# A change to a kernel

A Trainium2 kernel in Tile for eight cores. Each change is traced through the code before it is run; then its result is given, and at the end why.

## The inputs

From the reference program:

~~~python
kernel_name = 'mk_flamingo_gated_d1_seqx_r8_05314f'
~~~

The reference program's inputs, by name, type and shape, before any split over the cores:

~~~text
x: bfloat16 [8, 56, 128]
ctx_1024: bfloat16 [8, 1500, 128]
g_xattn: bfloat16 [1]
g_ffn: bfloat16 [1]
L0_xattn_w_q: bfloat16 [128, 1024]
L0_xattn_w_k: bfloat16 [128, 1024]
L0_xattn_w_v: bfloat16 [128, 1024]
L0_xattn_w_o: bfloat16 [1024, 128]
L0_ffn_router_w: bfloat16 [128, 14]
L0_ffn_rms_w: bfloat16 [14, 128]
L0_ffn_w1: bfloat16 [14, 128, 256]
L0_ffn_w2: bfloat16 [14, 256, 128]
L0_ffn_rms_w_s: bfloat16 [2, 128]
L0_ffn_w1_s: bfloat16 [2, 128, 256]
L0_ffn_w2_s: bfloat16 [2, 256, 128]
~~~

## The kernel

This version passes the check below.

~~~python
import concourse.bass as bass
import concourse.tile as tile
from concourse import mybir
F32 = mybir.dt.float32
BF16 = mybir.dt.bfloat16
ACT = mybir.ActivationFunctionType
ALU = mybir.AluOpType
AX = mybir.AxisListType
ET = mybir.EngineType
T = 56
D = 128
E_R = 14
E_S = 2
EPS_LN = 1e-5
EPS_RMS = 1.1920929e-07
EPS_GATE = 1e-9
def input_shard_spec():
    core = ("core_a", "core_b", "hbm")
    return {"x": (core, None, None), "ctx_1024": (core, None, None)}
def kernel(tc, ins, outs):
    nc = tc.nc
    with nc.allow_low_precision(reason="bf16 operands of matmuls"):
        with tc.sbuf_pool(name="sb", bufs=1) as sb, tc.psum_pool(name="ps", bufs=1) as ps:
            with tc.manual_schedule(engines={ET.PE, ET.Activation, ET.DVE, ET.SP}):
                _body(tc, nc, ins, outs[0], sb, ps)
def _body(tc, nc, ins, out, sb, ps):
    def st(shape, dt, name):
        return sb.tile(shape, dt, name=name)
    V, S, G, PE = nc.vector, nc.scalar, nc.gpsimd, nc.tensor
    x = st([T, D], BF16, "x")
    ctx = st([D, D], BF16, "ctx")
    wq = [st([D, 512], BF16, f"wq{c}") for c in range(2)]
    wk = [st([D, 512], BF16, f"wk{c}") for c in range(2)]
    wv = st([D, 1024], BF16, "wv")
    wo = st([D, 8, D], BF16, "wo")
    w1 = st([D, 16, 256], BF16, "w1")
    w2 = st([D, 16, 256], BF16, "w2")
    rw = st([D, E_R], BF16, "rw")
    W1, W2 = ins["L0_ffn_w1"], ins["L0_ffn_w2"]
    W1S, W2S = ins["L0_ffn_w1_s"], ins["L0_ffn_w2_s"]
    nc.sync.dma_start(out=x[:], in_=ins["x"][0, :, :])
    nc.sync.dma_start(out=ctx[:], in_=ins["ctx_1024"][0, 0:D, :])
    for c in range(2):
        cs = slice(512 * c, 512 * c + 512)
        nc.sync.dma_start(out=wk[c][:], in_=ins["L0_xattn_w_k"][:, cs])
        nc.sync.dma_start(out=wq[c][:], in_=ins["L0_xattn_w_q"][:, cs])
    nc.sync.dma_start(out=wv[:], in_=ins["L0_xattn_w_v"][:, :])
    for b in range(2):
        nc.sync.dma_start(out=wo[:, 4 * b:4 * b + 4],
                          in_=ins["L0_xattn_w_o"][512 * b:512 * b + 512, :].rearrange("(c p) d -> p c d", p=D))
    nc.sync.dma_start(out=rw[:], in_=ins["L0_ffn_router_w"][:, :])
    nc.sync.dma_start(out=w1[:, 0:2], in_=W1S[:, :, :].rearrange("e d f -> d e f"))
    nc.sync.dma_start(out=w1[:, 2:16], in_=W1[:, :, :].rearrange("e d f -> d e f"))
    nc.sync.dma_start(out=w2[:, 0:2], in_=W2S[:, :, :].rearrange("e (p c) d -> p e (c d)", c=2))
    for a in (0, 7):
        nc.sync.dma_start(out=w2[:, 2 + a:9 + a], in_=W2[a:a + 7, :, :].rearrange("e (p c) d -> p e (c d)", c=2))
    S.preload_act_table_set("natural_log_exp_and_others")
    identf = st([D, D], F32, "identf")
    mask = st([D, 2, 64], BF16, "mask")
    rmsw = st([D, D], BF16, "rmsw")
    gb = st([D, 2], BF16, "gb")
    ro = st([D, D], BF16, "ro")
    hg = [st([D, 8, T], BF16, f"hg{i}") for i in range(3)]
    hl = [st([D, 6, T], BF16, f"hl{i}") for i in range(2)]
    pn = [st([D, 6, T], BF16, f"pn{c}") for c in range(2)]
    V.memset(mask[:].rearrange("p a b -> p (a b)").bitcast(F32), 0.0)
    V.memset(rmsw[:].bitcast(F32), 0.0)
    with tc.manual_schedule(engines={ET.Pool}):
        G.memset(identf[:], 0.0)
        G.affine_select(out=identf[:], in_=identf[:], compare_op=ALU.not_equal, fill=1.0,
                        base=0, pattern=[[-1, D]], channel_multiplier=1)
        G.affine_select(out=mask[:], in_=mask[:], compare_op=ALU.is_ge, fill=-100.0,
                        base=0, pattern=[[0, 2], [-1, 64]], channel_multiplier=1)
        G.dma_start(out=gb[:, 0:1], in_=ins["g_xattn"][:].unsqueeze(0).to_broadcast([D, 1]))
        G.dma_start(out=gb[:, 1:2], in_=ins["g_ffn"][:].unsqueeze(0).to_broadcast([D, 1]))
        G.dma_start(out=rmsw[0:2, :], in_=ins["L0_ffn_rms_w_s"][:, :])
        G.dma_start(out=rmsw[2:16, :], in_=ins["L0_ffn_rms_w"][:, :])
        for t in pn:
            G.memset(t[:, 4:6, :], 0.0)
        G.memset(ro[:], 0.0)
        for t in hl:
            G.memset(t[:, 4:6, :], 0.0)
    warm = st([D, D], BF16, "warm")
    V.memset(warm[:].bitcast(F32), 0.0)
    def keep_warm(dst, n):
        for _ in range(n):
            PE.matmul(dst[:], warm[:], warm[:], start=True, stop=True)
    cst = st([T, 4], F32, "cst")
    e12 = EPS_LN * EPS_RMS / (1.0 + EPS_RMS)
    for j, v in enumerate((EPS_LN, e12, -0.5)):
        V.memset(cst[:, j:j + 1], v)
    eps1, eps12, mhalf = cst[:, 0:1], cst[:, 1:2], cst[:, 2:3]
    ones = st([D, 1], BF16, "ones")
    V.memset(ones[:], 1.0)
    e = [st([D, 5, T], BF16, f"e{c}") for c in range(2)]
    for t in e:
        V.memset(t[:, 4, 0:8], 1.0)
    kz = [st([D, 4, T], BF16, f"k{c}") for c in range(2)]
    vt = [st([D, 4, 64], BF16, f"vt{b}") for b in range(2)]
    i100 = st([D, 2, 64], BF16, "i100")
    i2 = st([D, T], BF16, "i2")
    r1 = st([D, 1], BF16, "r1")
    rb_ = st([D, 1], BF16, "r2b")
    xc = st([D, D], BF16, "xc")
    xc2 = st([D, D], BF16, "xc2")
    xct = st([D, D], BF16, "xct")
    me = st([D, E_R], BF16, "me")
    for t in (xc, r1, rb_, xc2, xct, me):
        V.memset(t[:], 0.0)
    ident = st([D, D], BF16, "ident")
    for t in vt:
        V.memset(t[:, :, T:64], 0.0)
    i56f = identf[0:T, 0:T]
    i56 = ident[0:T, 0:T]
    i8 = st([D, T], BF16, "i8")
    V.tensor_scalar(i100[:], identf[:, None, 0:64].to_broadcast([D, 2, 64]), 100.0, None, ALU.mult)
    V.tensor_copy(ident[:], identf[:])
    def stats(src, name):
        s6 = st([T, 6], F32, name + "6")
        mv = st([T, 2], F32, name + "mv")
        V.bn_stats(s6[:], src)
        if name == "s1":
            V.tensor_scalar(i8[:], identf[:, 0:T], 0.125, None, ALU.mult)
        V.bn_aggr(mv[:], s6[:])
        return mv
    def rsqrt(r, var, eps, name):
        l = st([T, 1], F32, name + "l")
        S.activation(l[:], var, ACT.Ln, bias=eps)
        S.activation(r, l[:], ACT.Exp, scale=-0.5)
    def mtile(shape, dt, name, bufs=2):
        return ps.tile(shape, dt, name=name, tag="m", bufs=bufs)
    sA = [ps.tile([D, 4, T], F32, name=f"s{c}", tag="s", bufs=2) for c in range(2)]
    sT = [ps.tile([D, 4, T], F32, name=f"st{c}", tag="t", bufs=2) for c in range(2)]
    def mask_s(c):
        PE.matmul(sA[c][:], i100[:].rearrange("p a b -> p (a b)"), mask[:, 0:1, 0:T].to_broadcast([D, 4, T]),
                  start=True, stop=False)
    def mask_t(c):
        PE.matmul(sT[c][:], mask[:].rearrange("q a k -> q (a k)"),
                  i100[:, 0:1, 0:T].to_broadcast([D, 4, T]), start=True, stop=False)
    mv1 = stats(x[:], "s1")
    V.tensor_tensor(i2[:], identf[:, 0:T], identf[:, 64:64 + T], ALU.add)
    V.tensor_scalar(xc[0:T], x[:], mv1[:, 0:1], None, ALU.subtract)
    fl0 = ps.tile([D, D], F32, name="fl0", tag="p", bufs=2)
    keep_warm(fl0, 9)
    mask_s(0)
    keep_warm(fl0, 4)
    ctp = mtile([D, T], F32, "ctp")
    PE.matmul(ctp[:], ctx[:], ident[:, 0:T], start=True, stop=True)
    rsqrt(r1[0:T], mv1[:, 1:2], eps1, "r1")
    ct = st([D, T], BF16, "ct")
    V.tensor_copy(ct[:], ctp[:])
    keep_warm(fl0, 3)
    xtp = mtile([D, T], F32, "xtp")
    PE.matmul(xtp[:], xc[:], ident[:, 0:T], start=True, stop=True)
    xt = st([D, T], BF16, "xt")
    V.tensor_copy(xt[:], xtp[:])
    mask_t(0)
    rbs = st([D, T], F32, "rbs")
    q = [st([D, 4, T], BF16, f"q{c}") for c in range(2)]
    def proj_k(c):
        kp = ps.tile([D, 4, T], F32, name=f"kp{c}", tag="p", bufs=2)
        for p in range(4):
            PE.matmul(kp[:, p, :], wk[c][:, p * D:(p + 1) * D], ct[:], start=True, stop=True)
        S.copy(kz[c][:], kp[:])
    def proj_q(c):
        qp = ps.tile([D, 4, T], F32, name=f"qp{c}", tag="p", bufs=2)
        for p in range(4):
            PE.matmul(qp[:, p, :], wq[c][:, p * D:(p + 1) * D], xt[:], start=True, stop=True)
        V.tensor_tensor(q[c][:], qp[:], rbs[:, None, :].to_broadcast([D, 4, T]), ALU.mult)
    lo_hi = (slice(0, 64), slice(64, 128))
    rows = (slice(0, T), slice(64, 64 + T))
    def scores(c):
        for p in range(4):
            for a in range(2):
                PE.matmul(sA[c][rows[a], p, :], q[c][lo_hi[a], p, :], kz[c][lo_hi[a], p, :],
                          start=False, stop=(p == 3))
    def scores_t(c):
        for p in range(4):
            for a in range(2):
                PE.matmul(sT[c][rows[a], p, :], kz[c][lo_hi[a], p, :], q[c][lo_hi[a], p, :],
                          start=False, stop=False)
    nm = [None] * 2
    def negmax(c):
        nm[c] = st([D, 4], BF16, f"nm{c}")
        V.tensor_reduce(nm[c][:], sA[c][:], axis=AX.X, op=ALU.max, negate=True)
    def add_max(c):
        for p in range(4):
            for a in range(2):
                PE.matmul(sT[c][rows[a], p, :], nm[c][rows[a], p:p + 1].to_broadcast([T, T]), i2[rows[a], :],
                          start=False, stop=(p == 3))
    def expo(c):
        S.activation(e[c][:, 0:4, :], sT[c][:], ACT.Exp)
    zr, rb = [None] * 2, [None] * 2
    def sums(c):
        z = mtile([D, 4], F32, f"z{c}")
        ef = e[c][:].rearrange("p a t -> p (a t)")
        for p in range(4):
            for a in range(2):
                PE.matmul(z[lo_hi[a], p:p + 1], ef[lo_hi[a], p * T:p * T + 64], ones[lo_hi[a], :],
                          start=True, stop=True)
        zr[c] = st([D, 4], BF16, f"zr{c}")
        V.reciprocal(zr[c][:], z[:])
    def spread(c):
        rb[c] = ps.tile([D, 4, T], F32, name=f"rb{c}", tag="t", bufs=2)
        for p in range(4):
            for a in range(2):
                PE.matmul(rb[c][lo_hi[a], p, :], zr[c][rows[a], p:p + 1].to_broadcast([T, 64]), i2[rows[a], :],
                          start=True, stop=True)
    def norm(c):
        V.tensor_tensor(pn[c][:, 0:4, :], e[c][:, 0:4, :], rb[c][:], ALU.mult)
    proj_k(0)
    rbp = mtile([D, T], F32, "rbp")
    PE.matmul(rbp[:], r1[:].to_broadcast([D, D]), i8[:], start=True, stop=True)
    V.tensor_copy(rbs[:], rbp[:])
    flm = mtile([D, D], F32, "flm")
    keep_warm(flm, 1)
    proj_q(0)
    keep_warm(flm, 2)
    proj_k(1)
    mask_s(1)
    proj_q(1)
    mask_t(1)
    scores(0)
    negmax(0)
    scores_t(0)
    scores(1)
    tg = st([D, 2], F32, "tg")
    tgh = st([D, 1], F32, "tgh")
    eg = st([D, 2], F32, "eg")
    S.activation(eg[:], gb[:], ACT.Exp, scale=2.0)
    negmax(1)
    V.tensor_scalar(eg[:], eg[:], 1.0, None, ALU.add)
    scores_t(1)
    vp = [ps.tile([D, 4, T], F32, name=f"vp{b}", tag="pm"[b], bufs=2) for b in range(2)]
    for p in range(8):
        PE.matmul(vp[p // 4][:, p % 4, :], wv[:, D * p:D * p + D], ct[:], start=True, stop=True)
    S.copy(vt[0][:, :, 0:T], vp[0][:])
    V.tensor_copy(vt[1][:, :, 0:T], vp[1][:])
    V.reciprocal(eg[:], eg[:])
    V.tensor_scalar(tg[:], eg[:], -2.0, 1.0, ALU.mult, ALU.add)
    G.tensor_scalar(tgh[:], tg[:, 1:2], 0.5, None, ALU.mult)
    add_max(0)
    expo(0)
    add_max(1)
    expo(1)
    u = [st([D, 4, D], BF16, f"u{b}") for b in range(2)]
    def make_u(b):
        up = ps.tile([D, 4, D], F32, name=f"up{b}", tag="ps"[b], bufs=2)
        for j in range(4):
            for a in range(2):
                PE.matmul(up[lo_hi[a], j, :], vt[b][lo_hi[a], j, :], wo[lo_hi[a], 4 * b + j, :],
                          start=True, stop=True)
        S.copy(u[b][:], up[:])
    make_u(0)
    sums(0)
    make_u(1)
    sums(1)
    spread(0)
    norm(0)
    spread(1)
    norm(1)
    rtp = ps.tile([D, 16], F32, name="rtp", tag="p", bufs=2)
    PE.matmul(rtp[:], rmsw[:], ident[:, 0:16], start=True, stop=True)
    rt = st([D, 16], BF16, "rt")
    S.copy(rt[:], rtp[:])
    rwx = st([D, 16, T], BF16, "rwx")
    G.tensor_copy(rwx[:], rt[:].unsqueeze(2).to_broadcast([D, 16, T]))
    fl3 = ps.tile([D, D], F32, name="fl3", tag="p", bufs=2)
    keep_warm(fl3, 2)
    o = mtile([D, D], F32, "o")
    for i in range(8):
        pf = pn[i // 4][:].rearrange("p a t -> p (a t)")
        j = i % 4
        PE.matmul(o[:], pf[:, j * T:j * T + D], u[i // 4][:, j, :], start=(i == 0), stop=(i == 7))
    x2 = st([T, D], F32, "x2")
    V.scalar_tensor_tensor(x2[:], o[0:T], tg[0:T, 0:1], x[:], ALU.mult, ALU.add)
    fl4 = ps.tile([D, D], F32, name="fl4", tag="s", bufs=2)
    keep_warm(fl4, 22)
    mv2 = stats(x2[:], "s2")
    V.tensor_scalar(xc2[0:T], x2[:], mv2[:, 0:1], None, ALU.subtract)
    seen = st([D, 1], BF16, "seen")
    V.tensor_copy(seen[:], rwx[:, 0, 0:1])
    rsqrt(rb_[0:T], mv2[:, 1:2], eps12, "r2")
    S.preload_act_table_set("silu_and_others")
    htp = mtile([D, T], F32, "htp")
    PE.matmul(htp[:], xc2[:], ident[:, 0:T], start=True, stop=True)
    va = st([T, 1], F32, "va")
    ra_ = st([T, 1], F32, "r2a")
    G.tensor_tensor(va[:], mv2[:, 1:2], eps1, ALU.add)
    G.tensor_tensor(ra_[:], va[:], mhalf, ALU.pow)
    nrh = st([T, 1], F32, "nrh")
    G.tensor_tensor(nrh[:], ra_[:], mhalf, ALU.mult)
    V.tensor_copy(xct[:, 0:T], htp[:])
    rbp2 = mtile([D, T], F32, "rbp2")
    PE.matmul(rbp2[:], rb_[:].to_broadcast([D, D]), ident[:, 0:T], start=True, stop=True)
    lp = mtile([D, E_R], F32, "lp")
    lpa = ps.tile([D, E_R], F32, name="lpa", tag="t", bufs=2)
    PE.matmul(lp[:], xct[:], rw[:], start=True, stop=True)
    PE.matmul(lpa[:], xct[:], rw[:], start=True, stop=True)
    ys = st([D, 16, T], BF16, "ys")
    ht = st([D, T], BF16, "ht")
    def scale_y(i):
        (G if i == 2 else V).tensor_tensor(ys[:, 4 * i:4 * i + 4, :], ht[:, None, :].to_broadcast([D, 4, T]),
                        rwx[:, 4 * i:4 * i + 4, :], ALU.mult)
    keep_warm(fl4, 6)
    m8 = st([T, 8], F32, "m8")
    bu = st([T, 1], F32, "bu")
    dl = st([T, E_R], F32, "dl")
    sel = st([T, E_R], F32, "sel")
    uu = st([T, E_R], F32, "uu")
    th = st([T, E_R], F32, "th")
    dn = st([T, E_R], F32, "dn")
    ex = st([T, E_R], F32, "ex")
    jnk2 = st([T, E_R], F32, "jnk2")
    junk = st([T, E_R], F32, "junk")
    zz = st([T, 2], F32, "zz")
    rd = st([T, 1], F32, "rd")
    rn = st([T, 1], F32, "rn")
    xs = st([T, D], F32, "xs")
    gs1 = st([D, 8, T], BF16, "gs1")
    hs = [st([D, 4, 2, T], BF16, f"hs{i}") for i in range(4)]
    hps, gbc = [], []
    def ffn1(i):
        hp = ps.tile([D, 4, 2, T], F32, name=f"hp{i}", tag="p" if i < 2 else "t", bufs=2)
        for j in range(4):
            for c in range(2):
                PE.matmul(hp[:, j, c, :], w1[:, 4 * i + j, c::2], ys[:, 4 * i + j, :], start=True, stop=True)
        hps.append(hp)
    def gates(lo, hi):
        g = ps.tile([D, hi - lo, T], F32, name=f"g{lo}", tag="s", bufs=2)
        for ex_ in range(lo, hi):
            PE.matmul(g[:, ex_ - lo, :], me[:, ex_ - 2:ex_ - 1].to_broadcast([D, D]), ident[:, 0:T],
                      start=True, stop=True)
        gbc.append(g)
    def silu(i, lo=0, hi=4):
        S.activation(hs[i][:, lo:hi], hps[i][:, lo:hi], ACT.Silu)
    def gate(i, lo=0, hi=4):
        gsrc = (gbc[0][:, lo - 2:hi - 2], gbc[0][:, lo + 2:hi + 2], gs1[:, lo:hi], gs1[:, 4 + lo:4 + hi])[i]
        h = hl[lo // 2][:, 0:4] if i == 3 else hg[i][:, 2 * lo:2 * hi]
        V.tensor_tensor(h.rearrange("p (e c) t -> p e c t", c=2), hs[i][:, lo:hi],
                        gsrc.unsqueeze(2).to_broadcast([D, hi - lo, 2, T]), ALU.mult)
    def tokens(dst, h, i, ex_, start, stop):
        for c in range(2):
            o_ = (2 * (ex_ % 2) + c) * T
            PE.matmul(dst[:], h[:, o_:o_ + D], w2[:, ex_, c * D:(c + 1) * D],
                      start=start and c == 0, stop=stop and c == 1)
    osh = mtile([D, D], F32, "osh")
    ort = mtile([D, T], F32, "ort")
    oro = ps.tile([D, D], F32, name="oro", tag="p", bufs=2)
    def features(exs, first, last):
        for ex_ in exs:
            for c in range(2):
                PE.matmul(ort[:], w2[:, ex_, c * D:(c + 1) * D], hg[ex_ // 4][:, 2 * (ex_ % 4) + c, :],
                          start=(ex_ == first and c == 0), stop=(ex_ == last and c == 1))
    V.tensor_tensor(ht[:], xct[:, 0:T], rbp2[:], ALU.mult)
    scale_y(2)
    V.max(m8[:], lp[0:T])
    scale_y(0)
    V.tensor_scalar(bu[:], m8[:, 0:1], m8[:, 1:2], nrh[:], ALU.add, ALU.mult)
    S.activation(uu[:], lpa[0:T], ACT.Tanh, bias=bu[:], scale=ra_[:])
    scale_y(1)
    V.tensor_scalar(sel[:], lp[0:T], m8[:, 1:2], None, ALU.is_ge)
    V.tensor_scalar(dl[:], lp[0:T], m8[:, 0:1], ra_[:], ALU.subtract, ALU.mult)
    V.scalar_tensor_tensor(me[0:T], uu[:], 1.0, sel[:], ALU.add, ALU.mult)
    scale_y(3)
    ffn1(0)
    ffn1(1)
    silu(0)
    gates(2, 8)
    ffn1(2)
    gates(8, 16)
    ffn1(3)
    S.activation(th[:], dl[:], ACT.Tanh, scale=0.5)
    silu(1)
    V.tensor_scalar(dn[:], th[:], -1.0, 1.0, ALU.mult, ALU.add)
    silu(2)
    S.copy(gs1[:], gbc[1][:])
    silu(3, 0, 2)
    silu(3, 2, 4)
    gate(0, 2)
    hs0 = hs[0][:].rearrange("p e c t -> p (e c t)")
    for ex_ in range(2):
        tokens(osh, hs0, 0, ex_, ex_ == 0, ex_ == 1)
    features((2, 3), 2, 11)
    V.reciprocal(dn[:], dn[:])
    gate(1)
    V.scalar_tensor_tensor(ex[:], th[:], 1.0, dn[:], ALU.add, ALU.mult)
    features(range(4, 8), 2, 11)
    S.activation(xs[:], osh[0:T], ACT.Copy, scale=tg[0:T, 1:2])
    G.tensor_tensor(xs[:], xs[:], x2[:], ALU.add)
    gate(2)
    features(range(8, 12), 2, 11)
    gate(3, 0, 2)
    gate(3, 2, 4)
    V.scalar_tensor_tensor(jnk2[:], sel[:], EPS_GATE, ex[:], ALU.add, ALU.mult, accum_out=zz[:, 0:1])
    V.scalar_tensor_tensor(junk[:], ex[:], 1.0, sel[:], ALU.mult, ALU.mult, accum_out=zz[:, 1:2])
    V.reciprocal(rd[:], zz[:, 0:1])
    S.copy(ro[:, 0:T], ort[:])
    hf = [t[:].rearrange("p e t -> p (e t)") for t in hl]
    for ex_ in range(12, 16):
        tokens(oro, hf[ex_ // 2 - 6], 3, ex_, ex_ == 12, False)
    PE.matmul(oro[:], ro[:], ident[:], start=False, stop=True)
    V.tensor_scalar(rd[:], rd[:], zz[:, 1:2], tgh[0:T], ALU.mult, ALU.mult)
    mine = st([T, D], BF16, "mine")
    V.scalar_tensor_tensor(mine[:], oro[0:T], rd[:], xs[:], ALU.mult, ALU.add)
    every = st([T // 2, 8, 2, D], BF16, "every")
    with tc.collective(replica_groups=[list(range(8))], shared_outs=[every[:]], sems=1) as cc:
        (recv,) = cc.sems
        inc = 0
        for c in range(2):
            inc += cc.remote_dma_broadcast_einops(every[:, :, c, :], mine[c::2, :], remote_sem=recv,
                                                  repeat="R p f -> S p R f")
        cc.wait_inc(recv, inc, acquire=[every[:]])
    nc.sync.dma_start(out=out[:, :, :].rearrange("r (p c) f -> p r (c f)", c=2),
                      in_=every[:].rearrange("p r c f -> p r (c f)"))
~~~

## The check

Each version is built for the chip and then run in the instruction-level simulator with its race detector on. The run must end, and the outputs must be finite and agree with the reference within bounds. A version can fail by a data race, a semaphore race, a deadlock, NaN or inf, wrong values, a read of memory that it has not written, or a refusal by the build. The simulator fills memory that was never written with NaN and refuses most reads of bytes that still belong to an earlier tile. Tile gives a tile its slot at its first write; tiles of one tag take their slots in the order in which the code first writes them, while other ready work may be reordered; a deadlock over slots is found when the kernel is built.

## Change 1, to the kernel above

~~~diff
--- before.py
+++ after.py
@@ -406,10 +406,8 @@
     every = st([T // 2, 8, 2, D], BF16, "every")
     with tc.collective(replica_groups=[list(range(8))], shared_outs=[every[:]], sems=1) as cc:
         (recv,) = cc.sems
-        inc = 0
-        for c in range(2):
-            inc += cc.remote_dma_broadcast_einops(every[:, :, c, :], mine[c::2, :], remote_sem=recv,
-                                                  repeat="R p f -> S p R f")
+        inc = cc.remote_dma_broadcast_einops(every[:], mine[:].rearrange_multi_partition("(p c) f -> p c f", c=2), remote_sem=recv,
+                                              repeat="R p c f -> S p R c f")
         cc.wait_inc(recv, inc, acquire=[every[:]])
     nc.sync.dma_start(out=out[:, :, :].rearrange("r (p c) f -> p r (c f)", c=2),
                       in_=every[:].rearrange("p r c f -> p r (c f)"))
~~~

### Trace

1. The diff has one hunk, at the tail. It removes `inc = 0` and the two-trip loop of `cc.remote_dma_broadcast_einops(every[:, :, c, :], mine[c::2, :], ...)`. It adds one broadcast with destination `every[:]`, source `mine[:].rearrange_multi_partition("(p c) f -> p c f", c=2)`, and pattern `"R p c f -> S p R c f"`. The wait `cc.wait_inc(recv, inc, acquire=[every[:]])` and the output DMA are kept. SBUF tiles `mine` [56,128] and `every` [28,8,2,128] and semaphore `recv` are touched. No pool tag, PSUM bank or tile shape changes.

2. Destination coverage. In the old code, c=0 writes `every[:, R, 0, :]` from partitions 0,2,...,54, and c=1 writes `every[:, R, 1, :]` from 1,3,...,55. In the new code, row p=0, rank R receives c=0 and c=1, 256 elements, 512 bytes. At p=27 the source rows are 54 and 55. Each rank slot R=0..7 is named once, so 28*8*2*128 elements are covered. Partition p is the only partition dim of the destination, and (c f) is contiguous within it. As arithmetic on names, the result is the same as before.

3. Semaphore. The old `inc` was the sum of two returned counts; the new one is a single returned count, and `wait_inc` takes that value. Could a leftover increment meet the wait early? Only one broadcast per core now raises `recv`, and the wait asks for the count returned by that call. Two calls no longer share the semaphore within a core. The suspicion closes.

4. Ordering. `mine` is written by `V.scalar_tensor_tensor(mine[:], oro[0:T], rd[:], xs[:], ALU.mult, ALU.add)`, covering all 56 rows before the broadcast. The output DMA reads `every[:]`, which the wait acquires. Both dependencies are named by tile, so no removed wait leaves them open.

5. Source access pattern. A row of `mine` is 128 bf16, 256 bytes. The rearranged form is, in flat element terms, [[2*128, 28], [128, 2], [1, 128]]: dim 0 steps two partitions, dim 1 steps one whole partition, dim 2 runs along the row. The old `mine[c::2, :]` was [[256, 28], [1, 128]], with partitions in dim 0 only. Thus the change moves a partition step into a later dim.

6. Does a DMA read such a source as intended? The Trainium skill's DMA page, under its rules for kernel authors, says that an SBUF-side pattern whose non-leading dim steps whole partitions mis-addresses: the partition comes from dim 0 only, and later steps stay inside that partition's row. Its exemption is a destination walked through a shape register; this operand is a source.

7. Trips under that rule. At p=0, c=0 reads partition 0, bytes 0..255 of `mine`, which is correct. At p=0, c=1 should read partition 1, but the step of 128 elements gives partition 0, bytes 256..511, past the row. At p=13, c=1 should be partition 27 and becomes partition 26 beyond the row. At p=27, c=1 should be 55 and becomes 54 beyond the row. Every odd token would carry foreign bytes.

8. Could the name save it? `rearrange_multi_partition` is a deliberate form, distinct from the `rearrange` used elsewhere in the kernel. The einops helper may cut the source per partition when it forms remote descriptors. Its lines and the check on its operands are left out. Two other outcomes stay open: a builder check that refuses a source with two partition dims, or a simulator that reads the pattern as flat indexing and returns the correct values.

9. Other legality. Source and destination are both bf16, so no cast. The source has 3 dims; the destination for one R is p, c, f. The count agrees: 28*2*128 = 7168 = 56*128. SBUF space is unchanged. These close.

10. Weighing. Steps 2, 3, 4 and 9 hold; the risk is the source's second partition dim in step 5. Under the documented rule a hardware walk of it is not legal, so a refusal of the operand when the broadcast is built is the leading forecast, ahead of foreign bytes in odd rows. A pass remains possible if the helper expands partitions itself.

Verdict before the run: the build refuses it (chance of passing: 40 in 100).

### Result

The version passed the check.

## Why change 1 passed

A near version was refused by the build:

~~~text
AssertionError: an SBUF operand that walks partition rows in a dim other than its first is built with AP.rearrange_multi_partition, not passed as a plain AP: AP(tensor=Tile(name='mine_630', shape=VecI64([128, 128]), dtype=dt.bfloat16, base_partition=0, manual_sbuf_range=None, manual_base_name=None, donated_from=None), offset=0, ap=[[256, 28], [128, 2], [1, 128]], const_val=None, runtime_checks=(), dep_tracking_offset=None)
~~~

From that version to this one:

~~~diff
--- before.py
+++ after.py
@@ -407,5 +407,5 @@
     with tc.collective(replica_groups=[list(range(8))], shared_outs=[every[:]], sems=1) as cc:
         (recv,) = cc.sems
-        inc = cc.remote_dma_broadcast_einops(every[:], mine[:].rearrange("(p c) f -> p c f", c=2), remote_sem=recv,
+        inc = cc.remote_dma_broadcast_einops(every[:], mine[:].rearrange_multi_partition("(p c) f -> p c f", c=2), remote_sem=recv,
                                               repeat="R p c f -> S p R c f")
         cc.wait_inc(recv, inc, acquire=[every[:]])
~~~

The riskiest place is the source operand of the single broadcast. `mine` holds one token per partition, so splitting its rows with `(p c) f -> p c f`, c=2, gives `[[256, 28], [128, 2], [1, 128]]`: dim 0 steps two partitions and dim 1 steps one whole partition. The near version passed exactly that through plain `rearrange`, and the build stopped on it, printing that pattern. Its message states the deciding rule: an SBUF operand that walks partition rows in a later dim is built with `AP.rearrange_multi_partition`. This version differs only in that method name, so the multi-partition walk is declared, the build accepts it, and the run's outputs agreed with the reference.

The other risks close in the code. `every[:]` is [28, 8, 2, 128], and `R p c f -> S p R c f` places token 2p+c of rank R at `every[p, R, c, :]`, the bytes the two old calls wrote. `inc` is now the one call's returned count, and `wait_inc` announces it with `acquire=[every[:]]`; that declaration holds no engine, but the later read of `every` by `nc.sync.dma_start` waits for the count.

The DMA page of the Trainium skill says a plain SBUF DMA pattern stepping partitions in a later dim mis-addresses on the chip. How the declared form is lowered is not printed, and its chip behaviour is not run.

The trace in hindsight. Step 10 went wrong. Step 8 rightly left the outcomes open and saw that `rearrange_multi_partition` is "a deliberate form, distinct from the `rearrange` used elsewhere", yet step 10 made "a refusal of the operand when the broadcast is built" the leading forecast. That assumed the builder would reject the pattern although the line uses a method whose name declares it. The printed code showed the contrast: every other reshaping uses plain `rearrange`, and only this operand, whose split crosses partition rows, uses the other method.

Steps 6 and 7 carried the skill's rule for ordinary SBUF-side DMA patterns over to this declared operand, so the claim that every odd token would carry foreign bytes was conditional and did not occur in the simulator. The numbers in steps 2, 5 and 9 recount correctly: 28*2*128 = 7168 = 56*128. Step 3 is right about the count, but its "the wait asks" misses that `wait_inc` only announces it and that the read of `every` waits.

To carry over. When a change merges sends of alternate rows into one SBUF operand that steps partitions in a later dim, check whether the operand is built with `AP.rearrange_multi_partition` or passed as a plain AP, which the builder refuses. Then check that source and destination name the same elements.
